# A change to a kernel

A Trainium2 kernel in raw Bass for eight cores. Each change is traced through the code before it is run; then its result is given, and at the end why.

## The inputs

The reference program's inputs, by name, type and shape, before any split over the cores:

~~~text
x: float32 [32, 64, 256]
ctx_2048: float32 [32, 64, 256]
itok_BxS_0_1023: int32 [32, 64]
g_xattn: float32 [4]
g_ffn: float32 [4]
L0_xattn_ln_w: float32 [256]
L0_xattn_ln_b: float32 [256]
L0_xattn_wq: float32 [2048, 256]
L0_xattn_wq_scale: float32 []
L0_xattn_q_in_scale: float32 [256]
L0_xattn_wqx: float32 [2048, 256]
L0_xattn_wqx_scale: float32 []
L0_xattn_qx_in_scale: float32 [256]
L0_xattn_wk: float32 [1024, 256]
L0_xattn_wk_scale: float32 []
L0_xattn_k_in_scale: float32 [256]
L0_xattn_wv: float32 [1024, 256]
L0_xattn_wv_scale: float32 []
L0_xattn_v_in_scale: float32 [256]
L0_xattn_w_kv_x: float32 [2048, 256]
L0_xattn_qln_w: float32 [128]
L0_xattn_qln_b: float32 [128]
L0_xattn_kln_w: float32 [128]
L0_xattn_kln_b: float32 [128]
L0_xattn_qxln_w: float32 [128]
L0_xattn_qxln_b: float32 [128]
L0_xattn_kxln_w: float32 [128]
L0_xattn_kxln_b: float32 [128]
L0_xattn_wproj: float32 [256, 4096]
L0_xattn_proj_w_scale: float32 []
L0_xattn_proj_in_scale: float32 []
L0_xattn_proj_smooth: float32 [4096]
L0_ffn_gate_w: float32 [32, 256]
L0_ffn_wg: float32 [32, 256, 176]
L0_ffn_wu: float32 [32, 256, 176]
L0_ffn_wd: float32 [32, 176, 256]
L0_ffn_swg: float32 [256, 352]
L0_ffn_swu: float32 [256, 352]
L0_ffn_swd: float32 [352, 256]
L1_xattn_q_w: float32 [256, 256]
L1_xattn_q_b: float32 [256]
L1_xattn_k_w: float32 [256, 256]
L1_xattn_k_b: float32 [256]
L1_xattn_v_w: float32 [256, 256]
L1_xattn_v_b: float32 [256]
L1_xattn_k_img_w: float32 [256, 256]
L1_xattn_k_img_b: float32 [256]
L1_xattn_v_img_w: float32 [256, 256]
L1_xattn_v_img_b: float32 [256]
L1_xattn_o_w: float32 [256, 256]
L1_xattn_o_b: float32 [256]
L1_xattn_norm_q_w: float32 [256]
L1_xattn_norm_k_w: float32 [256]
L1_xattn_norm_k_img_w: float32 [256]
L1_ffn_W_up: float32 [1024, 256]
L1_ffn_W_gate: float32 [1024, 256]
L1_ffn_W_down: float32 [256, 1024]
L2_xattn_Wq: float32 [256, 256]
L2_xattn_bq: float32 [256]
L2_xattn_Wkv: float32 [256, 512]
L2_xattn_bkv: float32 [512]
L2_xattn_Wp: float32 [256, 256]
L2_xattn_bp: float32 [256]
L2_ffn_gate_w: float32 [1024, 256]
L2_ffn_gate_b: float32 [1024]
L2_ffn_val_w: float32 [1024, 256]
L2_ffn_val_b: float32 [1024]
L2_ffn_out_w: float32 [256, 1024]
L2_ffn_out_b: float32 [256]
L3_xattn_W_kvc: float32 [256, 64]
L3_xattn_W_dq: float32 [256, 96]
L3_xattn_W_uq: float32 [96, 2048]
L3_xattn_W_qr: float32 [96, 1024]
L3_xattn_W_uk: float32 [64, 2048]
L3_xattn_W_kr: float32 [64, 64]
L3_xattn_W_uv: float32 [64, 2048]
L3_xattn_W_o: float32 [2048, 256]
L3_ffn_w_gate: float32 [1024, 256]
L3_ffn_w_up: float32 [1024, 256]
L3_ffn_w_down: float32 [256, 1024]
~~~

## The kernel

This version passes the check below. Parts that the changes do not touch are left out, as marked.

~~~python
import numpy as np
from contextlib import ExitStack
import concourse.bass as bass
from concourse import mybir
F32 = mybir.dt.float32
BF16 = mybir.dt.bfloat16
F32R = mybir.dt.float32r
I32 = mybir.dt.int32
F8 = mybir.dt.float8e4
I16 = mybir.dt.int16
F16 = mybir.dt.float16
U16 = mybir.dt.uint16
# ... lines 13 to 15 left out
P = 128
CORES = 8
B_ALL, S, D = 32, 64, 256
B = B_ALL // CORES
T = B * S
NT = T // P
T_KEYS = B_ALL * S
NT_KEYS = T_KEYS // P
KD = D // P
BPT = P // S
# ... lines 26 to 28 left out
class Stage:
# ... lines 30 to 37 left out
    def sb(self, name, shape, dt=F32):
        return self.ctx.enter_context(self.nc.sbuf_tensor(f"{self.name}_{name}", shape, dt))
    def ps(self, name, shape, dt=F32):
        return self.ctx.enter_context(self.nc.psum_tensor(f"{self.name}_{name}", shape, dt))
# ... lines 42 to 58 left out
class Steps:
    def __init__(self, eng, sem, first=0):
        self.eng, self.sem, self.first, self.count = eng, sem, first, 0
    def __call__(self, ins):
        self.count += 1
        ins.then_inc(self.sem, 1)
        self.eng.wait_ge(self.sem, self.first + self.count)
# ... lines 66 to 80 left out
ROPE = 64
# ... lines 82 to 105 left out
class RowNorm:
# ... lines 107 to 111 left out
    def count(self, nc, dve, src):
# ... lines 113 to 133 left out
L0_SCALAR_ORDER = (("turned", 1), ("copy_probs", 0), ("normals", 2, 0), ("exp", 1), ("normals", 2, 1), ("scale_out", 0), ("high", 2))
L0_VECTOR_ORDER = (("count", 2, 0), ("quantise", -1, 0), ("shifts", 2, 0), ("quantise", -1, 1), ("count", 2, 1), ("soft", 1), ("shifts", 2, 1), ("norm_probs", 1), ("low", 1))
def l0_xattn(nc, a, env):
    HD = P
    NG, BLOCKS = a["l0_w"].shape[0], a["l0_w"].shape[3]
    HP = (BLOCKS - 4) // 2
    SCALE = float(1.0 / np.sqrt(HD))
# ... lines 141 to 146 left out
    with ExitStack() as hold:
        sb = lambda name, shape, dt=F32: hold.enter_context(nc.sbuf_tensor(f"l0x_{name}", shape, dt))
        keys_home = env.KT[:].rearrange("p j t -> p (j t)").bitcast(F32)
# ... lines 150 to 161 left out
        with Stage(nc, "l0x") as st:
# ... lines 163 to 184 left out
            ps = st.ps("ps", [P, 8, 512])
            ps_ab = ps[:, 0:2, :].rearrange("p a (j c) -> p a j c", c=P)
            ps_n = ps[:, 2:4, :].rearrange("p b c -> p (b c)").rearrange("p (j c) -> p j c", c=P)
            ps_s = ps[:, 4, 0:2 * BPT * S].rearrange("p (a b t) -> p a b t", a=2, b=BPT)
            ps_p = ps[:, 5, 0:2 * P].rearrange("p (a c) -> p a c", a=2)
            ps_o = ps[:, 5:5 + BPT, 2 * P:2 * P + 2 * HP * S].rearrange("p b (c s) -> p b c s", s=S)
# ... lines 191 to 198 left out
            with st.block() as block:
# ... lines 200 to 218 left out
                def _(pool):
# ... lines 220 to 225 left out
                    nc.gpsimd.tensor_copy(env.identb[:], ident[:]).then_inc(ident_made, 1)
# ... lines 227 to 235 left out
                def _(pe):
# ... lines 237 to 262 left out
                    def score(m):
                        pe.wait_ge(g("qk_copied"), m + 1)
                        pe.wait_ge(g("soft_step"), 2 * m)
                        for att in range(2):
                            for b in range(BPT):
                                ins = mm(ps_s[:, att, b, :], qT[:, att, b].rearrange("p h s -> p (h s)"), kT[:, att, b * S:(b + 1) * S], start=True, stop=True)
# ... lines 269 to 275 left out
                    def mix(m):
                        pe.wait_ge(g("p_copied"), m + 1)
                        for att in range(2):
                            for b in range(BPT):
                                rows = slice(b * S, (b + 1) * S)
                                ins = mm(ps_o[:, b, att * HP:(att + 1) * HP, :], value[rows, m % VALUES, att, :], pT[rows, att, :], start=True, stop=True)
# ... lines 282 to 298 left out
                def _(act):
# ... lines 300 to 310 left out
                    def turned(m):
# ... lines 312 to 326 left out
                    def scale_out(m):
                        act.wait_ge(g("o_made"), m + 1)
                        act.wait_ge(g("cat_made"), m)
                        for c in range(2 * HP):
                            ins = nc.scalar.activation(y[:, c, :].rearrange("p (b s) -> p b s", s=S), ps_o[:, :, c, :], ACT.Copy,
# ... lines 332 to 340 left out
                    for part in range(env.PARTS):
                        at = slice(part * env.E, (part + 1) * env.E)
                        nc.scalar.copy(own_expert[at, :], env.identb[at, at]).then_inc(expert_made, 1)
                    act.wait_ge(expert_made, env.PARTS)
                    nc.scalar.copy(env.expert_of[:].rearrange("e (x c) -> e x c", x=env.E),
                                   own_expert[:].unsqueeze(2).to_broadcast([env.PARTS * env.E, env.E, env.expert_of.shape[1] // env.E]))
# ... lines 347 to 364 left out
                    in_turn({"normals": normals, "turned": turned, "exp": exp, "copy_probs": copy_probs, "scale_out": scale_out, "high": high}, L0_SCALAR_ORDER, UNITS)
                @block.vector
                def _(dve):
                    tt, ts = nc.vector.tensor_tensor, nc.vector.tensor_scalar
                    def count(m, att):
# ... lines 370 to 384 left out
                    def soft(m):
# ... lines 386 to 388 left out
                        link(nc.vector.tensor_reduce(top[:], flat(ps_s), AX.X, ALU.max))
                        link(tt(flat(scores[:]), flat(ps_s), top[:].unsqueeze(2).to_broadcast([P, 2 * BPT, S]), ALU.subtract))
# ... lines 391 to 416 left out
                    first.count(nc, dve, X)
# ... lines 418 to 420 left out
                    second.count(nc, dve, h)
# ... lines 422 to 435 left out
                    in_turn({"count": count, "shifts": shifts, "soft": soft, "norm_probs": norm_probs, "quantise": quantise, "low": low}, L0_VECTOR_ORDER, UNITS)
# ... lines 437 to 444 left out
def mx_exponents(nc, link, x, work, shared):
    low = shared[:, 0, 0:x.shape[1] // MX_BLOCK]
# ... lines 447 to 456 left out
def mx_back(nc, clipped, least, out):
    split = lambda v: v.rearrange("p (b i) -> p b i", i=MX_BLOCK)
    blocks = clipped.shape[1] // MX_BLOCK
    return nc.vector.tensor_tensor(split(out), split(clipped), least[:, 0:blocks].unsqueeze(2).to_broadcast([P, blocks, MX_BLOCK]), ALU.mult)
def mx_scale(nc, link, x, eighth, clipped, shared, least, largest):
    blocks = x.shape[1] // MX_BLOCK
# ... lines 463 to 493 left out
class Ahead:
    def __init__(self, nc, a, env, sb):
        self.nc, self.a, self.env = nc, a, env
# ... lines 497 to 507 left out
        names = ("k_loaded", "cleared", "l1f_loaded", "l2f_loaded0", "l2f_loaded1", "l2f_loaded2", "mx_loaded0", "mx_loaded1", "summed", "totalled", "gamma_step",
                 "scaled", "ternary0", "ternary1", "ternary2", "ternary3", "ternary4", "ternary5", "whole", "v_made", "v_copied", "v_step", "v_shifted", "v_clipped", "v_rounded",
                 "k_made", "k_read", "k_step", "parts_made", "mx_step", "mx_made", "turned", "copied")
        self.sem = {name: env.sem(f"ahead_{name}") for name in names}
    def banks(self, st):
        self.ps, self.ps_t = st.ps("ps_ahead", [P, DEPTH, V_CHUNK]), st.ps("ps_turn", [P, 8, P], BF16)
# ... lines 514 to 517 left out
    def load(self, sp):
        a, g, env = self.a, self.sem, self.env
        H = a["l1f_downT"].shape[0]
# ... lines 521 to 525 left out
    def load_mx(self, sp, j):
        w = self.a[("L3_ffn_w_gate", "L3_ffn_w_up")[j]]
        sp.dma_start(self.stage[:, self.MX_PLACE[j], :].rearrange("p (r c) -> p r c", c=w.shape[1]), w.rearrange("(r p) c -> p r c", p=P)).then_inc(self.sem[f"mx_loaded{j}"], 16)
    def load_l2f(self, sp, j):
        w = self.a[("l2f_gateT", "l2f_valT", "l2f_outT")[j]]
        sp.dma_start(self.stage[:, self.L2F_PLACE[j], :].rearrange("p (r c) -> p r c", c=w.shape[1]), w.rearrange("(r p) c -> p r c", p=P)).then_inc(self.sem[f"l2f_loaded{j}"], 16)
# ... lines 532 to 583 left out
    def turn(self, pe, kind, i):
# ... lines 585 to 595 left out
        for j in range(8):
            ins = self.nc.tensor.transpose(self.ps_t[:, j, :], src[j], self.env.identb[:])
        ins.then_inc(g["turned"], 1)
# ... lines 599 to 625 left out
    def whole_values(self, act, o, half):
        act.wait_ge(self.sem["v_clipped"], o + 1)
        if o > 0:
            act.wait_ge(self.sem["turned"], TURN["v", 1] + 1)
        self.nc.scalar.activation(self.rounded[:, half * MX_WIDE:(half + 1) * MX_WIDE], self.half_values(o, half), ACT.Identity,
                                  bias=self.shifts[:, 1:2]).then_inc(self.sem["v_rounded"], 1)
    def ternary(self, i):
        env, j = self.env, i
        H = env.l1f_up.shape[2] // 2
# ... lines 635 to 640 left out
    def round_ternary(self, act, j, step, half):
        g = self.sem
        _, w, out = self.ternary(j)
        rows = slice(half * w.shape[1] // 2, (half + 1) * w.shape[1] // 2)
# ... lines 645 to 655 left out
    def magnitude(self, act, j, step):
        g = self.sem
        _, w, _ = self.ternary(j)
        act.wait_ge(g["l1f_loaded"] if j < 3 else g[f"l2f_loaded{j - 3}"], 48 if j < 3 else 16)
        each, width = SUM_PIECES // w.shape[1], w.shape[1] * w.shape[2] // SUM_PIECES
# ... lines 661 to 665 left out
    def copy(self, act, kind, i):
        env = self.env
        act.wait_ge(self.sem["turned"], TURN[kind, i] + 1)
# ... lines 669 to 671 left out
        elif kind == "k":
            dst, src = env.KT[:, :, i * P:(i + 1) * P], self.ps_t[:]
# ... lines 674 to 690 left out
    def scale(self, dve, i):
        g, env = self.sem, self.env
# ... lines 693 to 696 left out
        count = self.env.l1f_down.shape[1] * P * D
        add, floor = (1e-8, 0.0) if i == 0 else (0.0, 1e-5)
        link = Steps(dve, g["gamma_step"], 2 * i)
        link(self.nc.vector.tensor_scalar(gamma, self.ps[:, 1, 0:last - first], 1.0 / count, add, ALU.mult, ALU.add))
# ... lines 701 to 718 left out
    def round_keys(self, dve, u, part):
# ... lines 720 to 739 left out
        elif part == 2:
# ... lines 741 to 743 left out
            else:
                dve.wait_ge(g["turned"], TURN["k", NT * u - 1] + 1)
# ... lines 746 to 752 left out
    def round_mx(self, dve, i, part):
# ... lines 754 to 773 left out
        else:
            if i > 0:
                dve.wait_ge(g["turned"], TURN["mx", i - 1] + 1)
            nc.vector.tensor_tensor(split(self.mx[:]), split(x), least, ALU.max).then_inc(g["mx_made"], 1)
def l0_ffn(nc, a, env):
    E = a["l0f_gateT"].shape[1]
    TOTAL = a["l0f_down"].shape[0]
    ROUTED = TOTAL - a["L0_ffn_swd"].shape[0]
# ... lines 782 to 788 left out
    PARTS, SLOT = 3, E
    rows = [min(P, TOTAL - b * P) for b in range(NB)]
    X, HT, ident, identb = env.X, env.HT, env.ident, env.identb
    with ExitStack() as hold:
        sb = lambda name, shape, dt=F32: hold.enter_context(nc.sbuf_tensor(f"l0f_{name}", shape, dt))
# ... lines 794 to 808 left out
        with Stage(nc, "l0f_route") as st:
            norm = RowNorm(st, "norm")
            h = env.KT[:].rearrange("p j t -> p (j t)").bitcast(F32)[:, 0:NT * D].rearrange("p (n d) -> p n d", d=D)
# ... lines 812 to 818 left out
            names = ("h_made", "x_turned", "x_copied", "l_made", "step", "exp_made", "found", "one_made", "parts_made", "turned", "copied")
            h_made, x_turned, x_copied, l_made, step, exp_made, found, one_made, parts_made, turned, copied = (st.sem(s) for s in names)
            wide = lambda v: v.unsqueeze(2).to_broadcast([P, NT, E])
            with st.block(clears=False) as block:
# ... lines 823 to 833 left out
                def _(pe):
# ... lines 835 to 852 left out
                    for n in range(NT):
                        ins = nc.tensor.transpose(ps_t[:, n, :], parts[:, n].rearrange("p a e -> p (a e)"), identb[:])
                    ins.then_inc(turned, 1)
                @block.scalar
                def _(act):
# ... lines 858 to 867 left out
                    act.wait_ge(turned, 1)
# ... lines 869 to 871 left out
                def _(dve):
                    tt, ts, link = nc.vector.tensor_tensor, nc.vector.tensor_scalar, Steps(dve, step)
                    norm.count(nc, dve, X)
# ... lines 875 to 981 left out
def l1_xattn(nc, a, env):
    NH = 16
    HD = D // NH
    HH = NH // KD
    EPS = 1e-6
    SCALE = 1.0 / np.sqrt(HD)
    X, ident, CT = env.X, env.ident, env.CT
    Q, K = range(2)
    env.down_x, env.down_loaded = env.ctx.enter_context(nc.sbuf_tensor("down_x", [P, 2, MX_WIDE], F32)), env.sem("down_loaded")
    c_twice = env.c_twice = env.ctx.enter_context(nc.sbuf_tensor("c_twice", [P, KD, NT * BPT, 2, S], F32))
    with Stage(nc, "l1x") as st:
# ... lines 993 to 1002 left out
        PAIRS, WITH_SUMS = NH // 2, 2 * HD + 2
# ... lines 1004 to 1007 left out
        ps = st.ps("ps", [P, 8, 512])
# ... lines 1009 to 1014 left out
        ps_s = [ps[:, 5 + k, :].rearrange("p (h t) -> p h t", t=S) for k in range(KD)]
        ps_p = [[blocks(ps[:, 3 + k, :]) for k in range(KD)], [blocks(bank_t), blocks(bank_k)]]
        ps_o = [bank[:, 0:PAIRS * WITH_SUMS].rearrange("p (j c) -> p j c", c=WITH_SUMS) for bank in (bank_o, bank_q)]
# ... lines 1018 to 1031 left out
        with st.block() as block:
# ... lines 1033 to 1043 left out
            def _(pool):
# ... lines 1045 to 1047 left out
                nc.gpsimd.affine_select(out=head_mask[:], in_=head_mask[:], compare_op=ALU.is_ge, fill=0.0, base=0,
                                        pattern=[[-HD, HH]], channel_multiplier=1).then_inc(g("masked"), 1)
                pool.wait_ge(g("masked"), 1)
                nc.gpsimd.affine_select(out=head_mask[:], in_=head_mask[:], compare_op=ALU.is_ge, fill=0.0, base=HD - 1,
                                        pattern=[[HD, HH]], channel_multiplier=-1).then_inc(g("masked"), 1)
# ... lines 1053 to 1057 left out
                for odd in range(2):
                    nc.gpsimd.memset(values[odd * S:(odd + 1) * S, :, :, 2 * HD + odd:2 * HD + odd + 1], 1.0).then_inc(g("ones_made"), 1)
# ... lines 1060 to 1068 left out
            def _(pe):
# ... lines 1070 to 1086 left out
                def score(n):
                    pe.wait_ge(g(f"keys_made{n}"), BPT)
                    pe.wait_ge(g("q_copied"), n + 1)
                    for k in range(KD):
                        if n > 0:
                            pe.wait_ge(g("scores_moved"), (n - 1) * KD + k + 1)
                        for b in range(BPT):
                            ins = mm(ps_s[k][b * S:(b + 1) * S], qkT[:, Q, n, k, b * S:(b + 1) * S], keys[:, n, b, k], start=True, stop=True)
# ... lines 1095 to 1104 left out
                def mix(n, k):
                    pe.wait_ge(g("p_copied"), n * KD + k + 1)
                    pe.wait_ge(g("ones_made"), 2)
                    for j in range(HH // 2):
                        pair = k * HH // 2 + j
                        for b in range(BPT):
                            ins = mm(ps_o[n][b * S:(b + 1) * S, pair, :], probsT[:, n, k, j, b * S:(b + 1) * S], values[:, n * BPT + b, pair, :], start=True, stop=True)
# ... lines 1112 to 1187 left out
            def _(dve):
# ... lines 1189 to 1204 left out
                def spread_values(n):
# ... lines 1206 to 1209 left out
                    for odd in range(2):
                        rows, cols = slice(odd * S, (odd + 1) * S), slice(odd * HD, (odd + 1) * HD)
                        ins = tt(values[rows, mine, :, cols], ps_v[rows, mine, :].rearrange("p b (j c) -> p b j c", c=2 * HD)[:, :, :, cols],
                                 b_v[rows, :].rearrange("p (j c) -> p j c", c=2 * HD)[:, :, cols].unsqueeze(1).to_broadcast([S, BPT, PAIRS, HD]), ALU.add)
                    ins.then_inc(g("values_made"), 1)
                def soft(n, k):
                    i = n * KD + k
                    dve.wait_ge(g("scores_made"), i + 1)
                    nc.vector.tensor_reduce(top[:, n, k, :], ps_s[k], AX.X, ALU.max).then_inc(g("found"), 1)
                    dve.wait_ge(g("found"), i + 1)
                    tt(scores[:, n, k], ps_s[k], top[:, n, k, :].unsqueeze(2).to_broadcast([P, HH, S]), ALU.subtract).then_inc(g("scores_moved"), 1)
                def scale_out(n):
                    dve.wait_ge(g("o_made"), n + 1)
                    nc.vector.reciprocal(inv[:, n], ps_o[n][:, :, 2 * HD:WITH_SUMS]).then_inc(g("inverted"), 1)
                    dve.wait_ge(g("inverted"), n + 1)
                    by_head = lambda v: v.rearrange("p j (e d) -> p j e d", d=HD)
                    tt(by_head(o[:, n, :].rearrange("p (j c) -> p j c", c=2 * HD)), by_head(ps_o[n][:, :, 0:2 * HD]),
                       inv[:, n].unsqueeze(3).to_broadcast([P, PAIRS, 2, HD]), ALU.mult).then_inc(g("o_scaled"), 1)
# ... lines 1228 to 1232 left out
                row_norm.count(nc, dve, X)
# ... lines 1234 to 1257 left out
def l2_ffn(nc, a, env):
    H = a["l2f_outT"].shape[0]
    HK = H // P
    HALF, HKH = H // 2, HK // 2
    X, identb = env.X, env.identb
    upT, downT, gamma = env.l2f_up, env.l2f_down, env.l2f_gamma
    with Stage(nc, "l2f") as st:
# ... lines 1265 to 1290 left out
        with st.block(clears=False) as block:
# ... lines 1292 to 1303 left out
            def _(dve):
# ... lines 1305 to 1332 left out
                row_norm.count(nc, dve, X)
# ... lines 1334 to 1373 left out
            def _(pe):
                def turn(n):
                    pe.wait_ge(xq_made, n + 1)
                    for k in range(KD):
                        ins = nc.tensor.transpose(ps_x[:, n, k, :], xq[:, n, k * P:(k + 1) * P], identb[:])
# ... lines 1379 to 1392 left out
                def turn_half(n, half):
# ... lines 1394 to 1396 left out
                    for k in range(HKH):
                        at = (half * HKH + k) * P
                        ins = nc.tensor.transpose(ps_i[:, half, k, :], iq[:, n, at:at + P], identb[:])
# ... lines 1400 to 1443 left out
class LowRank:
    LOADS = 7
    def __init__(self, nc, a, env):
        self.nc, self.a = nc, a
        self.ctx = env.ctx.enter_context(ExitStack())
        sb = lambda name, shape, dt=F32: self.ctx.enter_context(nc.sbuf_tensor(f"l3x_{name}", shape, dt))
        self.QC, self.KVC, self.HD, self.NH = a["L3_xattn_W_dq"].shape[1], a["L3_xattn_W_kvc"].shape[1], 128, a["l3x_uq"].shape[1]
# ... lines 1451 to 1454 left out
        raw = lambda name, width: self.ctx.enter_context(nc.sbuf_tensor(f"l3x_{name}", [self.HD, self.NH, width], F32))
# ... lines 1456 to 1487 left out
class DownMx:
    LINKS = (2, 2, 1, 1, 1, 0)
    PIECES = 2
    def __init__(self, nc, a, env, st):
        self.nc, self.a, self.env = nc, a, env
        self.x, self.loaded = env.down_x, env.down_loaded
        self.work, self.shared = st.sb("mx_work", [P, MX_WIDE]), st.sb("mx_shared", [P, 3, MX_WIDE // MX_BLOCK])
        self.out, self.ps = st.sb("mx_out", [P, self.PIECES, MX_WIDE], BF16), st.ps("mx_ps", [P, MX_WIDE // P, P], BF16)
        self.step, self.made, self.turned, self.copied = (st.sem(f"mx_{s}") for s in ("step", "made", "turned", "copied"))
# ... lines 1497 to 1519 left out
    def tensor(self, pe, i):
# ... lines 1521 to 1523 left out
        for j in range(MX_WIDE // P):
            ins = self.nc.tensor.transpose(self.ps[:, j, :], self.out[:, i, j * P:(j + 1) * P], self.env.identb[:])
        ins.then_inc(self.turned, 1)
    def scalar(self, act, i):
        act.wait_ge(self.turned, i + 1)
# ... lines 1529 to 1531 left out
def l1_ffn(nc, a, env):
    H = a["l1f_downT"].shape[0]
    HK = H // P
    X, ident = env.X, env.ident
    upT, downT, gamma = env.l1f_up, env.l1f_down, env.l1f_gamma
    low = env.low_rank = LowRank(nc, a, env)
    with Stage(nc, "l1f") as st:
        row_norm = RowNorm(st, "norm")
        xh, xT = st.sb("xh", [P, NT, D]), st.sb("xT", [P, KD, T])
        act_up, hidden = st.sb("act_up", [P, DEPTH, T]), st.sb("hidden", [P, DEPTH, T])
        out_scale = st.sb("out_scale", [P, 1])
        mx = DownMx(nc, a, env, st)
        BANK = 512
        ps_up, ps_gate, ps_y = (st.ps(s, [P, DEPTH, BANK]) for s in ("ps_up", "ps_gate", "ps_y"))
        ps_x = st.ps("ps_x", [P, NT, KD, P])
        names = ("scale_made", "xh_made", "x_turned", "x_copied", "up_made", "gate_made", "silu_made", "hidden_made", "down_made", "added")
        scale_made, xh_made, x_turned, x_copied, up_made, gate_made, silu_made, hidden_made, down_made, added = (st.sem(s) for s in names)
        with st.block(clears=False) as block:
            @block.sync
            def _(sp):
                low.load(sp)
            @block.gpsimd
            def _(pool):
                row_norm.power(nc, env, pool)
                st.clear_used()
            @block.tensor
            def _(pe):
                def down(b):
                    pe.wait_ge(hidden_made, b + 1)
                    for n in range(NT):
                        ins = nc.tensor.matmul(ps_y[:, n, 0:D], hidden[:, b % DEPTH, n * P:(n + 1) * P], downT[:, b, :], start=(b == 0), stop=(b == HK - 1))
                    ins.then_inc(down_made, 1)
                pe.wait_ge(xh_made, NT)
                for n in range(NT):
                    for k in range(KD):
                        ins = nc.tensor.transpose(ps_x[:, n, k, :], xh[:, n, k * P:(k + 1) * P], ident[:])
                ins.then_inc(x_turned, 1)
                pe.wait_ge(x_copied, 1)
                for b in range(HK):
                    for first, ps, read, done in ((0, ps_up, silu_made, up_made), (H, ps_gate, hidden_made, gate_made)):
                        if b >= DEPTH:
                            pe.wait_ge(read, b - DEPTH + 1)
                        for k in range(KD):
                            ins = nc.tensor.matmul(ps[:, b % DEPTH, 0:T], upT[:, k, first + b * P:first + (b + 1) * P], xT[:, k, :], start=(k == 0), stop=(k == KD - 1))
                        ins.then_inc(done, 1)
                    if b in MX_TURNS_AT:
                        mx.tensor(pe, MX_TURNS_AT.index(b))
                    if b > 0:
                        down(b - 1)
                down(HK - 1)
            @block.scalar
            def _(act):
                act.wait_ge(x_turned, 1)
                nc.scalar.copy(xT[:].rearrange("p k (n t) -> p n k t", t=P), ps_x[:]).then_inc(x_copied, 1)
                for b in range(HK):
                    act.wait_ge(up_made, b + 1)
                    if b >= DEPTH:
                        act.wait_ge(hidden_made, b - DEPTH + 1)
                    nc.scalar.activation(act_up[:, b % DEPTH, :], ps_up[:, b % DEPTH, 0:T], ACT.Silu, scale=gamma[:, 0:1]).then_inc(silu_made, 1)
                    if b in MX_TURNS_AT:
                        mx.scalar(act, MX_TURNS_AT.index(b))
                act.wait_ge(mx.copied, mx.PIECES)
            @block.vector
            def _(dve):
                row_norm.count(nc, dve, X)
                for n in range(NT):
                    row_norm.apply(nc, dve, xh[:, n, :], X, n).then_inc(xh_made, 1)
                nc.vector.tensor_tensor(out_scale[:], gamma[:, 2:3], env.gates[:, 5:6], ALU.mult).then_inc(scale_made, 1)
                for part in MX_PARTS_AT[-1]:
                    mx.vector(dve, *part)
                for b in range(HK):
                    dve.wait_ge(silu_made, b + 1)
                    dve.wait_ge(gate_made, b + 1)
                    if b >= DEPTH:
                        dve.wait_ge(down_made, b - DEPTH + 1)
                    nc.vector.scalar_tensor_tensor(out=hidden[:, b % DEPTH, :], in0=ps_gate[:, b % DEPTH, 0:T], scalar=gamma[:, 1:2], in1=act_up[:, b % DEPTH, :],
                                                   op0=ALU.mult, op1=ALU.mult).then_inc(hidden_made, 1)
                    for part in MX_PARTS_AT.get(b, ()):
                        mx.vector(dve, *part)
                dve.wait_ge(scale_made, 1)
# ... lines 1612 to 1617 stand in the diff
F16_STEP = 2.0 ** -24
L2_BANKS, L2_BANK, L2_PIECES = 7, 512, 3
def score_pieces(units):
    last, all_pieces = [0] * L2_BANKS, []
    for m in range(units):
        at = m * (T_KEYS // L2_BANK) % L2_BANKS
        long_first = at == L2_BANKS - 2
        widths = (2, 1, 1) if long_first else (1, 2, 1)
        firsts = (0, 2, 3) if long_first else (2, 0, 3)
        for k, (width, first) in enumerate(zip(widths, firsts)):
            banks = [(at + b) % L2_BANKS for b in range(width)]
            assert banks == list(range(banks[0], banks[0] + width))
            all_pieces.append((first * L2_BANK, width * L2_BANK, banks[0], max(last[b] for b in banks)))
            for b in banks:
                last[b] = L2_PIECES * m + k + 1
            at += width
    return all_pieces
def l2_xattn(nc, a, env):
    NH, HD, PARTS = L2_HEADS, L2_HEAD, L2_PARTS
    ROWS = PARTS * HD
    QSCALE = float(1.0 / np.sqrt(HD))
    X, ident, identb = env.X, env.ident, env.identb
    with ExitStack() as hold:
        sb = lambda name, shape, dt=F32: hold.enter_context(nc.sbuf_tensor(f"l2x_{name}", shape, dt))
        PAIR, BASE = 2, L2_BASE
        NB2 = NH // PAIR
        QT, KT, V, v_scale = sb("QT", [P, NB2, T], BF16), env.KT, env.V, env.v_scale
        q_scale, minus_q_scale = sb("q_scale", [P, NT, NH]), sb("minus_q_scale", [P, NT, NH])
        w_p = sb("w_p", [P, KD, D])
        p_bias = sb("p_bias", [P, D])
        with Stage(nc, "l2x_queries") as st:
            norm = RowNorm(st, "norm")
            w_q, bias = st.sb("w_q", [P, KD, D]), st.sb("bias", [P, D])
            xh, xT = st.sb("xh", [P, NT, D]), st.sb("xT", [P, KD, T])
            qk, scale, inv = st.sb("qk", [P, NT, D]), st.sb("scale", [P, NT, NH]), st.sb("inv", [P, NT, NH])
            parts_wide = st.sb("parts", [P, NT, NH, BASE], BF16)
            parts = parts_wide[:, :, :, 0:ROWS].rearrange("p n h (a d) -> p (n h) a d", d=HD)
            low, FEW = env.low_rank, 5
            ps_w = st.ps("ps_w", [P, low.PLACES, 512])
            ps_x, ps_q = st.ps("ps_x", [P, NT, KD, P]), st.ps("ps_q", [P, NT, D])
            ps_t = st.ps("ps_t", [P, NT, NB2, P], BF16)
            names = ("cleared", "loaded", "xh_made", "x_turned", "x_copied", "projected", "step", "parts_made", "turned", "copied")
            cleared, loaded, xh_made, x_turned, x_copied, projected, step, parts_made, turned, copied = (st.sem(s) for s in names)
            with st.block(clears=False) as block:
                @block.sync
                def _(sp):
                    sp.dma_start(w_q[:], a["L2_xattn_Wq"].rearrange("(k p) o -> p k o", p=P)).then_inc(loaded, 16)
                    sp.dma_start(bias[:], a["L2_xattn_bq"].partition_broadcast(P)).then_inc(loaded, 16)
                    sp.dma_start(w_p[:], a["L2_xattn_Wp"].rearrange("(k p) o -> p k o", p=P)).then_inc(loaded, 16)
                    sp.dma_start(p_bias[:], a["L2_xattn_bp"].partition_broadcast(P)).then_inc(loaded, 16)
                @block.gpsimd
                def _(pool):
                    norm.power(nc, env, pool)
                    pool.wait_ge(x_turned, 1)
                    nc.gpsimd.memset(parts_wide[:], 0.0).then_inc(cleared, 1)
                    st.clear_used()
                @block.tensor
                def _(pe):
                    low.multiply(pe, ps_w, range(FEW))
                    pe.wait_ge(xh_made, NT)
                    for t in range(NT):
                        for k in range(KD):
                            ins = nc.tensor.transpose(ps_x[:, t, k, :], xh[:, t, k * P:(k + 1) * P], ident[:])
                    ins.then_inc(x_turned, 1)
                    pe.wait_ge(loaded, 64)
                    pe.wait_ge(x_copied, 1)
                    for t in range(NT):
                        for k in range(KD):
                            ins = nc.tensor.matmul(ps_q[:, t, :], xT[:, k, t * P:(t + 1) * P], w_q[:, k, :], start=(k == 0), stop=(k == KD - 1))
                    ins.then_inc(projected, 1)
                    low.multiply(pe, ps_w, range(FEW, low.NH))
                    pe.wait_ge(parts_made, 1)
                    for t in range(NT):
                        for j in range(NB2):
                            ins = nc.tensor.transpose(ps_t[:, t, j, :], parts_wide[:, t, PAIR * j:PAIR * (j + 1), :].rearrange("p h r -> p (h r)"), identb[:])
                        ins.then_inc(turned, 1)
                @block.scalar
                def _(act):
                    low.copy(act, ps_w, range(FEW))
                    act.wait_ge(x_turned, 1)
                    nc.scalar.copy(xT[:].rearrange("p k (n t) -> p n k t", t=P), ps_x[:]).then_inc(x_copied, 1)
                    low.copy(act, ps_w, range(FEW, low.NH))
                    act.wait_ge(low.copied, low.NH)
                    for t in range(NT):
                        act.wait_ge(turned, t + 1)
                        nc.scalar.copy(QT[:, :, t * P:(t + 1) * P], ps_t[:, t]).then_inc(copied, 1)
                @block.vector
                def _(dve):
                    tt, ts = nc.vector.tensor_tensor, nc.vector.tensor_scalar
                    link = Steps(dve, step)
                    heads = qk[:].rearrange("p n (h d) -> p (n h) d", d=HD)
                    flat = lambda v: v[:].rearrange("p n h -> p (n h)")
                    wide = lambda v: flat(v).unsqueeze(2).to_broadcast([P, NT * NH, HD])
                    norm.count(nc, dve, X)
                    for n in range(NT):
                        norm.apply(nc, dve, xh[:, n, :], X, n).then_inc(xh_made, 1)
                    dve.wait_ge(projected, 1)
                    link(tt(qk[:], ps_q[:], bias[:].unsqueeze(1).to_broadcast([P, NT, D]), ALU.add))
                    link(ts(qk[:], qk[:], QSCALE, None, ALU.mult))
                    link(nc.vector.tensor_reduce(flat(scale), heads, AX.X, ALU.max, apply_absolute_value=True))
                    link(ts(scale[:], scale[:], 1.0 / 127.0, LEAST, ALU.mult, ALU.max))
                    link(nc.vector.reciprocal(inv[:], scale[:]))
                    link(tt(heads, heads, wide(inv), ALU.mult))
                    link(ts(qk[:], qk[:], ROUND, -ROUND, ALU.add, ALU.add))
                    link(ts(qk[:], qk[:], 127.0, -127.0, ALU.min, ALU.max))
                    link(nc.vector.tensor_copy(q_scale[:], scale[:]))
                    link(ts(minus_q_scale[:], scale[:], -1.0, None, ALU.mult))
                    dve.wait_ge(cleared, 1)
                    for part in range(PARTS):
                        link(nc.vector.tensor_copy(parts[:, :, part, :], heads))
                    dve.sem_inc(parts_made, 1)
        out = sb("out", [P, NT, D])
        with Stage(nc, "l2x") as st:
            WIDE, TURNS_OUT = T_KEYS // 2, L2_LAG + 1
            HT8 = NT_KEYS // 2
            UNITS = NH * NT
            pieces = score_pieces(UNITS)
            LN255 = float(np.log(255.0))
# ... lines 1736 to 1742 stand in the diff
            half = lambda j: slice(j * WIDE, (j + 1) * WIDE)
            bank_of = lambda bank, width: ps_s[:, bank * L2_BANK:bank * L2_BANK + width]
            read_by = lambda m, j: L2_PIECES * (m + 1) if j else L2_PIECES * m + (1 if pieces[L2_PIECES * m][1] == WIDE else 2)
            larger_found = st.sem("larger_found")
            with st.block() as block:
                @block.sync
                def _(sp):
                    for m in range(UNITS):
                        p = m % TURNS_OUT
                        if m >= TURNS_OUT:
                            sp.wait_ge(o_made, m - TURNS_OUT + 1)
                        for j in range(2):
                            sp.wait_ge(exp_made, read_by(m, j))
# ... lines 1756 to 1761 stand in the diff
                        first, width, bank, free_after = pieces[L2_PIECES * m + k]
                        if free_after > 0:
                            pe.wait_ge(exp_made, free_after)
                        for c in range(0, width, L2_BANK):
# ... lines 1766 to 1778 stand in the diff
                    in_turn({"score": score, "mix": mix}, L2_TENSOR_ORDER, UNITS)
                @block.scalar
                def _(act):
                    def exp(m, k):
                        h, n = divmod(m, NT)
                        group, of_group = divmod(h, L2_GROUP)
                        first, width, bank, _ = pieces[L2_PIECES * m + k]
                        if k == 0:
                            if m >= TURNS_OUT:
                                for j in range(2):
                                    act.wait_ge(turned[m % TURNS_OUT][j], 16 * (m // TURNS_OUT))
                            act.wait_ge(shift_made, m + 1)
                            if n == 0 and of_group == 0 and group >= DEPTH:
                                act.wait_ge(summed, 3 * (group - DEPTH + 1))
                        nc.scalar.activation(r[:, m % TURNS_OUT, first:first + width], bank_of(bank, width), ACT.Exp, scale=q_scale[:, n, h:h + 1],
                                             bias=shift[:, m % DEPTH:m % DEPTH + 1], accum_out=sums[:, group % DEPTH, n, of_group, k:k + 1]).then_inc(exp_made, 1)
                    for m in range(UNITS):
                        for k in range(L2_PIECES):
                            exp(m, k)
                @block.vector
                def _(dve):
                    def find(m, k):
                        _, width, bank, _ = pieces[L2_PIECES * m + k]
                        dve.wait_ge(s_made, L2_PIECES * m + k + 1)
                        if m >= DEPTH and k == 0:
                            dve.wait_ge(larger_found, m - DEPTH + 1)
                        nc.vector.tensor_reduce(top[:, m % DEPTH, k:k + 1], bank_of(bank, width), AX.X, ALU.max).then_inc(topped, 1)
                    def largest(m):
                        p = slice(m % DEPTH, m % DEPTH + 1)
                        dve.wait_ge(topped, L2_PIECES * (m + 1))
                        if m >= DEPTH:
                            dve.wait_ge(shift_made, m - DEPTH + 1)
                        nc.vector.tensor_reduce(larger[:, p], top[:, m % DEPTH, :], AX.X, ALU.max).then_inc(larger_found, 1)
                    def move(m):
                        h, n = divmod(m, NT)
                        p = slice(m % DEPTH, m % DEPTH + 1)
                        if m >= DEPTH:
                            dve.wait_ge(exp_made, L2_PIECES * (m - DEPTH + 1))
                        dve.wait_ge(larger_found, m + 1)
                        nc.vector.tensor_scalar(shift[:, p], larger[:, p], minus_q_scale[:, n, h:h + 1], LN255, ALU.mult, ALU.add).then_inc(shift_made, 1)
                    def finish(m):
                        group, of_group = divmod(m, NT * L2_GROUP)
                        if of_group < NT * L2_GROUP - 1:
                            return
                        link = Steps(dve, summed, 3 * group)
                        if group > 0:
                            dve.wait_ge(out_made, group)
                        dve.wait_ge(exp_made, L2_PIECES * (m + 1))
                        link(nc.vector.tensor_reduce(total[:], sums[:, group % DEPTH], AX.X, ALU.add))
                        link(nc.vector.reciprocal(total[:], total[:]))
                        link(nc.vector.tensor_scalar(total[:], total[:], LEAST, 1.0 / F16_STEP, ALU.max, ALU.mult))
                        dve.wait_ge(o_made, m + 1)
                        cols = slice(group * L2_GROUP * HD, (group + 1) * L2_GROUP * HD)
                        by_head = lambda v: v.rearrange("p n (h d) -> p n h d", d=HD)
                        nc.vector.tensor_tensor(by_head(out[:, :, cols]), by_head(ps_o[:]),
                                                total[:].unsqueeze(3).to_broadcast([P, NT, L2_GROUP, HD]), ALU.mult).then_inc(out_made, 1)
                    in_turn({"find": find, "largest": largest, "move": move, "finish": finish}, L2_VECTOR_ORDER, UNITS)
        with Stage(nc, "l2x_out") as st:
            oT, y = st.sb("oT", [P, KD, T]), st.sb("y", [P, NT, D])
            ps_t, ps_y = st.ps("ps_t", [P, KD, T]), st.ps("ps_y", [P, NT, D])
            turned, scaled, y_made, y_read, added = (st.sem(s) for s in ("turned", "scaled", "y_made", "y_read", "added"))
            with st.block() as block:
                @block.tensor
                def _(pe):
                    for k in range(KD):
                        for n in range(NT):
                            ins = nc.tensor.transpose(ps_t[:, k, n * P:(n + 1) * P], out[:, n, k * P:(k + 1) * P], ident[:])
                    ins.then_inc(turned, 1)
                    pe.wait_ge(scaled, KD)
                    for n in range(NT):
                        for k in range(KD):
                            ins = nc.tensor.matmul(ps_y[:, n, :], oT[:, k, n * P:(n + 1) * P], w_p[:, k, :], start=(k == 0), stop=(k == KD - 1))
                    ins.then_inc(y_made, 1)
                @block.scalar
                def _(act):
                    act.wait_ge(turned, 1)
                    for k in range(KD):
                        nc.scalar.activation(oT[:, k, :], ps_t[:, k, :], ACT.Copy, scale=v_scale[:, k:k + 1]).then_inc(scaled, 1)
                @block.vector
                def _(dve):
# ... lines 1859 to 1862 left out
def l3_xattn(nc, a, env):
    low = env.low_rank
    QC, KVC, HD, NH, LR, HALF, q_up, v_out = low.QC, low.KVC, low.HD, low.NH, low.LR, ROPE // 2, low.q_up, low.v_out
    LOOKBACK = 8
    SCALE = float(1.0 / np.sqrt(HD + ROPE).astype(np.float32))
    BIG = 1e30
    HH, UNITS, PAIRS = NH // 2, 2 * NT, NH // 4
    X, ident, identb, CT = env.X, env.ident, env.identb, env.CT
    with Stage(nc, "l3x") as st:
# ... lines 1872 to 1882 left out
        old_keys = env.KT[:].rearrange("p j t -> p (j t)").bitcast(F32)
# ... lines 1884 to 1889 left out
        ps = st.ps("ps", [P, 8, 512])
# ... lines 1891 to 1894 left out
        ps_s = lambda u: ps[:, 6 + u % 2, :].rearrange("p (h t) -> p h t", t=S)
        ps_p = lambda u: ps[:, q_bank(u), :].rearrange("p (j t) -> p j t", t=P)
        ps_o = lambda u: ps[:, q_bank(u) + 1, :].rearrange("p (j t) -> p j t", t=P)
# ... lines 1898 to 1909 left out
        wide_heads = lambda v: v.unsqueeze(1).to_broadcast([P, HH, *v.shape[1:]])
# ... lines 1911 to 1913 left out
        with st.block(clears=False) as block:
# ... lines 1915 to 1933 left out
            def _(pe):
# ... lines 1935 to 1956 left out
                def score(u):
# ... lines 1958 to 1962 left out
                    mm(ps_s(u), identb[:], wide_heads(bias[:, n, :]), start=True, stop=False)
                    pe.wait_ge(g("qT_copied"), u + 1)
                    for h in range(HH):
                        for b in range(BPT):
                            ins = mm(ps_s(u)[rows_of(b), h, :], qT[:, u, h, rows_of(b)], keysT[:, n * P + b * S:n * P + (b + 1) * S], start=False, stop=(h == HH - 1))
# ... lines 1968 to 1975 left out
                def mix(u):
# ... lines 1977 to 1979 left out
                    for b in range(BPT):
                        ins = mm(ps_o(u)[:, :, rows_of(b)], values[:, tile_of(u) * BPT + b].rearrange("p h c -> p (h c)"), probsT[:, u, :, rows_of(b)], start=True, stop=True)
# ... lines 1982 to 2044 left out
            def _(act):
# ... lines 2046 to 2057 left out
                def copy_mix(u):
                    act.wait_ge(g("o_made"), u + 1)
                    nc.scalar.copy(oT[:, u], ps_o(u)).then_inc(g("o_copied"), 1)
# ... lines 2061 to 2098 left out
            def _(dve):
# ... lines 2100 to 2123 left out
                def soft(u):
                    dve.wait_ge(g("scores_made"), u + 1)
                    nc.vector.tensor_reduce(top[:, u, :], ps_s(u), AX.X, ALU.max).then_inc(g("found"), 1)
                    dve.wait_ge(g("found"), u + 1)
                    tt(scores[:, u], ps_s(u), wide_keys(top[:, u, :]), ALU.subtract).then_inc(g("moved"), 1)
# ... lines 2129 to 2139 left out
                row_norm.count(nc, dve, X)
# ... lines 2141 to 2159 left out
def l3_ffn(nc, a, env):
    H = a["L3_ffn_w_gate"].shape[0]
    HK = H // P
    HALF, HKH = H // 2, HK // 2
    X, identb = env.X, env.identb
    upT, downT = env.l3f_up, env.l3f_down
    with Stage(nc, "l3f") as st:
# ... lines 2167 to 2186 left out
        with st.block(clears=False) as block:
# ... lines 2188 to 2192 left out
            def _(dve):
                row_norm.count(nc, dve, X)
                def round_x(n, p):
# ... lines 2196 to 2198 left out
                    assert link.count == X_LINKS
                    dve.wait_ge(xq_made, n + 1)
                def round_inter(n):
# ... lines 2202 to 2208 left out
                    assert link.count == MX_LINKS - 1
# ... lines 2210 to 2227 left out
            def _(pe):
                def up(n, p):
# ... lines 2230 to 2232 left out
                    for k in range(KD):
                        ins = nc.tensor.transpose(ps_x[:, p, k, :], xq[:, p, k * P:(k + 1) * P], identb[:])
# ... lines 2235 to 2243 left out
                def turn_half(n, half):
# ... lines 2245 to 2247 left out
                    for k in range(HKH):
                        at = (half * HKH + k) * P
                        ins = nc.tensor.transpose(ps_i[:, half, k, :], iq[:, at:at + P], identb[:])
# ... lines 2251 to 2286 left out
class Env:
    def __init__(self, nc, a, ctx):
        sb = lambda name, shape, dt=F32: ctx.enter_context(nc.sbuf_tensor(name, shape, dt))
# ... lines 2290 to 2294 left out
        self.small = sb("small", [P, a["small"].shape[1]])
        self.E, self.PARTS = a["l0f_gateT"].shape[1], 3
        self.ident = sb("ident", [P, P])
        self.identb = sb("identb", [P, P], BF16)
# ... lines 2299 to 2302 left out
    def keep(self, nc, a):
        sb = lambda name, shape, dt=F32: self.ctx.enter_context(nc.sbuf_tensor(name, shape, dt))
        for layer, hidden, dt in (("l3f", a["L3_ffn_w_gate"].shape[0], BF16), ("l2f", a["l2f_outT"].shape[0], BF16), ("l1f", a["l1f_downT"].shape[0], F32)):
# ... lines 2306 to 2312 left out
        self.KT = sb("KT", [P, L2_HEADS // 2, T_KEYS], BF16)
# ... lines 2314 to 2316 left out
        self.expert_of = self.routing.enter_context(nc.sbuf_tensor(
            "expert_of", [self.PARTS * self.E, a["l0f_down"].shape[0] - a["L0_ffn_swd"].shape[0]], BF16))
        early = lambda name, shape: self.routing.enter_context(nc.sbuf_tensor(name, shape, F32))
# ... lines 2320 to 2324 left out
        env = Env(nc, a, ctx)
# ... lines 2326 to 2331 left out
def laid_out(v):
    heads = v["L0_xattn_wk"].shape[0] // P
# ... lines 2334 to 2357 left out
    for w in ("uq", "uk", "uv"):
        old = v.pop(f"L3_xattn_W_{w}")
        v[f"l3x_{w}"] = old.reshape(old.shape[0], -1, P).transpose(2, 1, 0)
    v["l3x_o"] = v.pop("L3_xattn_W_o").reshape(-1, P, D).transpose(1, 0, 2)
    return v
def kernel(**inputs):
# ... lines 2364 to 2375 left out
    a = {name[3:]: nc.dram_tensor(name, v.shape, mybir.dt.from_np(v.dtype), kind="ExternalInput").ap() for name, v in arrays[0].items()}
# ... lines 2377 to 2380 left out
~~~

## The check

Each version is built for the chip and then run in the instruction-level simulator with its race detector on. The run must end, and the outputs must be finite and agree with the reference within bounds. A version can fail by a data race, a semaphore race, a deadlock, NaN or inf, wrong values, a read of memory that it has not written, or a refusal by the build. The simulator fills memory that was never written with NaN and refuses most reads of bytes that still belong to an earlier tile.

## Change 1, to the kernel above

~~~diff
--- before.py
+++ after.py
@@ -1612,6 +1612,7 @@
                 dve.wait_ge(down_made, HK)
                 nc.vector.scalar_tensor_tensor(out=X[:], in0=ps_y[:, :, 0:D], scalar=out_scale[:], in1=X[:], op0=ALU.mult, op1=ALU.add).then_inc(added, 1)
 L2_LAG = 2
+WARM_BETWEEN, WARM_MIX = 3, 2
 L2_TENSOR_ORDER = (("score", 1, 2), ("score", 2, 0), ("score", 2, 1), ("mix", -L2_LAG))
 L2_VECTOR_ORDER = (("find", 1, 2), ("largest", 1), ("move", 1), ("find", 2, 0), ("find", 2, 1), ("finish", -L2_LAG))
 L2_GROUP = 4
@@ -1736,7 +1737,9 @@
             r, rT = st.sb("r", [P, TURNS_OUT, T_KEYS], I16), st.sb("rT", [P, TURNS_OUT, NT_KEYS, P], I16)
             top, larger, shift = st.sb("top", [P, DEPTH, L2_PIECES]), st.sb("larger", [P, DEPTH]), st.sb("shift", [P, DEPTH])
             sums, total = st.sb("sums", [P, DEPTH, NT, L2_GROUP, L2_PIECES]), st.sb("total", [P, NT, L2_GROUP])
-            ps_s, ps_o = st.ps("ps_s", [P, L2_BANKS * L2_BANK]), st.ps("ps_o", [P, NT, L2_GROUP * HD])
+            ps_s, last_bank = st.ps("ps_s", [P, L2_BANKS * L2_BANK]), st.ps("last_bank", [P, L2_BANK])
+            ps_o = last_bank[:, 0:NT * L2_GROUP * HD].rearrange("p (n c) -> p n c", n=NT)
+            unread = last_bank[:, NT * L2_GROUP * HD:]
             names = ("s_made", "topped", "shift_made", "exp_made", "o_made", "summed", "out_made")
             s_made, topped, shift_made, exp_made, o_made, summed, out_made = (st.sem(s) for s in names)
             turned = [[st.sem(f"turned{p}{j}") for j in range(2)] for p in range(TURNS_OUT)]
@@ -1756,6 +1759,9 @@
                             sp.dma_start_transpose(rT[:, p, j * HT8:(j + 1) * HT8, :], r[:, p, half(j)]).then_inc(turned[p][j], 16)
                 @block.tensor
                 def _(pe):
+                    def keep_warm(count):
+                        for _ in range(count):
+                            nc.tensor.matmul(unread, env.identb[:], KT[:, 0, 0:unread.shape[1]], start=True, stop=True)
                     def score(m, k):
                         h, n = divmod(m, NT)
                         rows = slice(h % PAIR * BASE, (h % PAIR + 1) * BASE)
@@ -1766,13 +1772,17 @@
                             ins = nc.tensor.matmul(bank_of(bank, width)[:, c:c + L2_BANK], QT[rows, h // PAIR, n * P:(n + 1) * P],
                                                    KT[rows, h // PAIR, first + c:first + c + L2_BANK], start=True, stop=True)
                         ins.then_inc(s_made, 1)
+                        mixed = m - (1 if k == L2_PIECES - 1 else 2) - L2_LAG
+                        if (mixed + 1) % (NT * L2_GROUP) > 0:
+                            keep_warm(WARM_BETWEEN)
                     def mix(m):
                         h, n = divmod(m, NT)
-                        for j in range(2):
-                            pe.wait_ge(turned[m % TURNS_OUT][j], 16 * (m // TURNS_OUT + 1))
                         group, of_group = divmod(h, L2_GROUP)
                         if n == 0 and of_group == 0:
                             pe.wait_ge(out_made, group)
+                        keep_warm(WARM_MIX)
+                        for j in range(2):
+                            pe.wait_ge(turned[m % TURNS_OUT][j], 16 * (m // TURNS_OUT + 1))
                         for t in range(NT_KEYS):
                             ins = nc.tensor.matmul(ps_o[:, n, of_group * HD:(of_group + 1) * HD], rT[:, m % TURNS_OUT, t, :].bitcast(F16), V[:, t, h * HD:(h + 1) * HD], start=(t == 0), stop=(t == NT_KEYS - 1))
                         ins.then_inc(o_made, 1)
~~~

### Trace

1. Hunks in order.
 - New constants `WARM_BETWEEN, WARM_MIX = 3, 2`.
 - `ps_o` becomes a view of a one-bank tensor `last_bank`, and `unread` is the rest of that bank.
 - A helper `keep_warm` issues matmuls into `unread` from `env.identb` and `KT`.
 - `score` calls it for three matmuls under a test on `mixed`.
 - `mix` moves its `turned` waits below the `out_made` wait, with two warm matmuls between.
 - No semaphore is added.

2. PSUM size. `ps_s` takes 7 x 512 fp32, or seven banks, and `last_bank` takes 512 fp32, the eighth. The total is eight, as many as the chip has. With NT = 2 and L2_GROUP = 4, `ps_o` occupies 8*HD columns. HD is `L2_HEAD`, which is defined on a line left out. For HD = 32 that is columns 0-255, and `unread` is 256-511. This fits.

3. Operands. `identb` is bf16 [128,128] and `KT[:, 0, 0:256]` is bf16 on 128 partitions; the output is fp32 in one bank. These are legal for TensorE. Who wrote `KT`? The printed `copy` has the destination `env.KT[:, :, i * P:(i + 1) * P]`, all partitions, in earlier work, and `score` reads the same tensor in this stage. `identb` comes from `nc.gpsimd.tensor_copy(env.identb[:], ident[:])` in l0. Both have producers.

4. Can `start=True` in `keep_warm` spoil a sum? The Trainium skill's PSUM page says the first matmul of a group clears the written bits of the whole bank for the quadrants written, but not the data. Every `mix` runs its NT_KEYS = 16 matmuls in one unbroken loop, beginning with `start=(t == 0)`, and warm matmuls stand before or after that loop. No open sum is hit, and finished `ps_o` data stays.

5. Moved waits in `mix`. `out_made` now comes before `turned`. For m = 8 (h = 4, n = 0), group = 1, so PE waits for `finish(7)`, which needs `exp_made` 24 and `o_made` 8, both earlier than this point. The wait makes no cycle. The two warm matmuls follow it, so here they cannot meet that group's reader.

6. Who else touches the eighth bank? `finish` does: `nc.vector.tensor_tensor(by_head(out[:, :, cols]), by_head(ps_o[:]), ...)`, for m = 7, 15 and so on, after `dve.wait_ge(o_made, m + 1)`. Warm matmuls in `score` therefore need to stay away from the interval between `mix(7)` and `out_made` 1. The test on `mixed` is the only guard there.

7. Which mix has last been issued when `score` runs? `L2_TENSOR_ORDER` lists score(+1, k=2), score(+2, k=0), score(+2, k=1), mix(-2). The body of `in_turn` is left out; the tuples give an offset and arguments, and negative offsets lag. At turn i, the scores precede `mix(i-2)`, so the last mix issued is i-3. For k=2, m = i+1 and `mixed` = i+1-1-2 = i-2. For k=0 or 1, m = i+2 and `mixed` = i+2-2-2 = i-2. The expression names the mix that is about to come, one later than the last one issued.

8. Trips by hand.
 - Turn 5: `mixed` = 3, 4%8 > 0, warm; last mix was 2. No reader.
 - Turn 9: `mixed` = 7, 8%8 = 0, no warm; last mix was 6, so nothing was reading. Then `mix(7)` issues.
 - Turn 10: `mixed` = 8, 9%8 = 1, so warm runs after score(11,2), score(12,0) and score(12,1). The last mix is 7, and `finish(7)` may be reading the bank.

9. Does another wait order these? `score(11,2)` waits on `exp_made` for the earlier users of its bank, about seven banks back, in units 9 or 10. Those exps need `move(9)` or `move(10)`. VectorE's turn 9 is find(10,2), largest(10), move(10), find(11,0), find(11,1), finish(7): all of them precede `finish(7)`. So these waits do not imply that its read has ended. `out_made` is awaited only in `mix(8)`, at the end of turn 10. Nothing orders the nine warm matmuls with the read.

10. The columns differ (256 up against 0-255), but the bank and all four quadrants are the same. The PSUM page says a TensorE write and a VectorE read in one bank and quadrant collide even at disjoint columns, and asks for semaphores per bank. `finish(7)` and the first warm matmuls are both released soon after `mix(7)`.

11. Weighing: space, operands, sums and the moved waits hold. The unordered access of `last_bank` at the group boundary stands, since the guard skips turn 9 instead of turn 10. The forecast is a PSUM bank conflict reported as a data race. The remaining doubt is the unseen `in_turn`.

Verdict before the run: it fails with a data race (chance of passing: 12 in 100).

### Result

The version failed with a data race.

~~~text
PsumBankConflict: PSUM bank conflict (core 0): DVE READ(l2x_last_bank) and the earlier PE WRITE(l2x_last_bank) both use PSUM bank 7, partitions 0-31, and nothing orders them: the earlier instruction is PE instruction #1650 and engine DVE is only synchronized with PE instructions through #1642.
Prior Instruction I-5695 :  PE Matmult out=[dt.float32@l2x_last_bank_set+128:[[512, 128], [1, 384]]] in=[dt.bfloat16@KT_set:[[16384, 128], [1, 384]], dt.bfloat16@identb_set:[[128, 128], [1, 128]]] start_tensor_calc=True stop_tensor_calc=True tile_size=(128, 128) tile_position=(0, 0) 
Current Instruction I-6818 : DVE TensorTensor wait:S[l2x_o_made]>=8 out=[dt.float32@l2x_out_set:[[512, 128], [256, 2], [1, 64]]] in=[dt.float32@l2x_last_bank_set:[[512, 128], [1, 128]], dt.float32@l2x_total_set:[[8, 128], [1, 8], [0, 16]]] op=AluOpType.mult  update:S[l2x_out_made]++1
~~~

## Why change 1 failed

Another version passed the same check. Against the failing version:

~~~diff
--- before.py
+++ after.py
@@ -1772,7 +1772,7 @@
                             ins = nc.tensor.matmul(bank_of(bank, width)[:, c:c + L2_BANK], QT[rows, h // PAIR, n * P:(n + 1) * P],
                                                    KT[rows, h // PAIR, first + c:first + c + L2_BANK], start=True, stop=True)
                         ins.then_inc(s_made, 1)
-                        mixed = m - (1 if k == L2_PIECES - 1 else 2) - L2_LAG
+                        mixed = m - (1 if k == L2_PIECES - 1 else 2) - L2_LAG - 1
                         if (mixed + 1) % (NT * L2_GROUP) > 0:
                             keep_warm(WARM_BETWEEN)
                     def mix(m):
~~~

The pair is named: a `keep_warm` matmul, writing 384 columns of `last_bank` from column 128, and the TensorTensor of `finish(7)`, which waits for `o_made` 8 and reads columns 0-127. The guard in `score` should skip warming while a finished group is being read, but its `mixed` names the wrong unit. At turn i the scores precede `mix(i-2)`, so the last mix issued is i-3, while the arithmetic gives i-2. At turn 9 `mixed` is 7 and warming is skipped, though only mix 6 has run. At turn 10 `mixed` is 8 and nine warm matmuls run after mix 7, before `mix(8)` waits for `out_made` 1. VectorE has seen PE only through #1642; the write is #1650.

The extra `- 1` makes turn 10 give 7 and skip; `mix(8)` then waits for the read before its own warming. This is a cure: the overlap itself goes.

Before the change no matmul wrote the bank in that window, since `mix(8)` waited for `out_made`. The rule is in the message and the PSUM page: a TensorE write and a VectorE read of one bank and quadrant collide even at disjoint columns. A chip could raise `PSUM_COLLISION` and return wrong data, so it could be harmed too (not run).

The trace in hindsight. The forecast was right, by the right cause; steps 7 and 8 decided it. False: step 3, `KT[:, 0, 0:256]`, is 0:384, and step 10, "256 up against 0-255", is 128 up against 0-127, both because step 2 supposed HD = 32 where the message gives 16. Step 9, "`out_made` is awaited only in `mix(8)`": `finish(15)` waits for it too, on VectorE; on PE the claim holds. Step 9's "units 9 or 10" is unit 10 for all three scores. Step 7 rested on the left-out `in_turn`; the result, which has warming after mix 7 and before its read is ordered, agrees with the order assumed.

To carry over. When filler matmuls share a PSUM bank with a result that VectorE reads, run the skip test by hand at the group boundary and compare the unit it names with the last mix actually issued; disjoint columns do not help.
